# A change to a kernel

A Trainium2 kernel in raw Bass. Each change is traced through the code before it is run; then its result is given, and at the end why.

## The inputs

From the reference program:

~~~python
kernel_name = 'mk_vit_tower_postln_d1_tok_img256_r4_62a9c7'
~~~

The reference program's inputs, by name, type and shape:

~~~text
x: float32 [4, 3, 224, 224]
L0_tok_ln1_g: float32 [192]
L0_tok_ln1_b: float32 [192]
L0_tok_W1: float32 [192, 64]
L0_tok_b1: float32 [64]
L0_tok_ln2_g: float32 [64]
L0_tok_ln2_b: float32 [64]
L0_tok_Wp1: float32 [64, 64]
L0_tok_bp1: float32 [64]
L0_tok_lnp_g: float32 [64]
L0_tok_lnp_b: float32 [64]
L0_tok_Wp2: float32 [64, 64]
L0_tok_bp2: float32 [64]
L0_ffn_gate_w: float32 [64, 8]
L0_ffn_gate_b: float32 [8]
L0_ffn_w1: float32 [8, 64, 256]
L0_ffn_b1: float32 [8, 256]
L0_ffn_w2: float32 [8, 256, 64]
L0_ffn_b2: float32 [8, 64]
~~~

## The kernel

This version passes the check below. Parts that the changes do not touch are left out, as marked.

~~~python
from contextlib import ExitStack
import numpy as np
import concourse.bass as bass
from concourse import mybir
F32 = mybir.dt.float32
F16 = mybir.dt.float16
U32 = mybir.dt.uint32
I32 = mybir.dt.int32
ACT = mybir.ActivationFunctionType
ALU = mybir.AluOpType
AX = mybir.AxisListType
B, CH, IMG, PATCH = 4, 3, 224, 8
HP = IMG // PATCH
ROWS = B * HP
W = HP
D = 64
D2 = 2 * D
PD = CH * PATCH * PATCH
HALF = PD // 2
GW = 4
NB = W // GW
BLK = GW * ROWS
T = ROWS * W
COPIES = 3
E = 8
F = 256
FC = F // 128
CAP = -(-5 * COPIES * T // (4 * E))
KT_FULL = T // 128
KT_REST = T - KT_FULL * 128
KT = KT_FULL + 1
NPAIR = KT_FULL // 2 + 1
LAST = NPAIR - 1
LASTW = (NB - 1) * GW
EPS = 1e-5
NORM_EPS = 1e-12
BIG = 3.4028234663852886e38
INF_AS = 10000.0
SPLIT = 256.0
WTOP = 8192.0
C_IDENT, C_STACK, C_BASE, C_IMAGE, C_RAMP = 0, 128, 192, 192 + ROWS, 192 + 2 * ROWS
C_COLS = C_RAMP + E
def shape_constants():
    c = np.zeros((128, C_COLS), np.float32)
    c[:, C_IDENT:C_IDENT + 128] = np.eye(128)
    c[:, C_STACK:C_STACK + D] = np.tile(np.eye(D), (2, 1))
    b, hp = np.divmod(np.arange(ROWS), HP)
    before = COPIES * (b[:, None] < b[None, :]) + (b[:, None] == b[None, :]) * (hp[:, None] < hp[None, :])
    c[:ROWS, C_BASE:C_BASE + ROWS] = before
    c[:ROWS, C_IMAGE:C_IMAGE + ROWS] = b[:, None] == b[None, :]
    c[:, C_RAMP:C_RAMP + E] = E - np.arange(E)
    return c
def add(n, k):
    return n + k if k else n
def vit_layer(nc, consts, x, ln1_g, ln1_b, W1, b1, ln2_g, ln2_b, Wp1, bp1, lnp_g, lnp_b, Wp2, bp2,
              gate_w, gate_b, w1, eb1, w2, eb2, out):
    with ExitStack() as ctx:
        def sb(name, shape, dt=F32):
            return ctx.enter_context(nc.sbuf_tensor(name, shape, dt))
        def sem(name):
            return ctx.enter_context(nc.semaphore(name))
# ... lines 62 to 68 left out
        half_neg = sb("half_neg", [ROWS, W])
# ... lines 70 to 96 left out
        room = sb("room", [ROWS, 3 * W * D])
        def part(at, *shape):
            n, axes = 1, " ".join(f"a{i}" for i in range(len(shape)))
            for k in shape:
                n *= k
            return room[:, at:at + n].rearrange(f"p ({axes}) -> p {axes}", **{f"a{i}": k for i, k in enumerate(shape)})
# ... lines 103 to 109 left out
        QH = sb("QH", [128, T], F16)
        QL = sb("QL", [128, T], F16)
        KHL = sb("KHL", [128, KT * 128], F16)
        f2 = sb("f2", [128, KT_FULL + 1, D])
        NE = 3
# ... lines 115 to 117 left out
        h2dup = sb("h2dup", [ROWS, GW, 2, D])
        xcol = sb("xcol", [128, BLK])
        xhl = sb("xhl", [128, 2, BLK], F16)
# ... lines 121 to 124 left out
        ohT = sb("ohT", [GW * E, ROWS])
        oh_all = sb("oh_all", [ROWS, W, E])
        ohs_all = sb("ohs_all", [ROWS, W, E])
        yb_all = sb("yb_all", [ROWS, W, D])
        h2_all = sb("h2_all", [ROWS, W, D])
        hm = ew1s[:].rearrange("p e f -> p (e f)")[:, 0:4 * BLK].rearrange("p (n t) -> p n t", n=4)
        yt = part(0, 4, GW, 2, D)
        ya = part(8 * GW * D, 6, GW, D)
        pt = part(14 * GW * D, 4, GW, D)
        rest = part(18 * GW * D, 3, GW, D)
        zeros = sb("zeros", [ROWS, GW, D])
        mask = sb("mask", [ROWS, GW, D], I32)
        fin_small = sb("fin_small", [ROWS, 8, GW])
        fin_t = sb("fin_t", [ROWS, 4, GW, D])
        outcomes = img[:].rearrange("p q w r -> p (q w r)").rearrange("p (k w d) -> p k w d", k=3, d=D)
        ok_all, od_all = outcomes[:, 0], outcomes[:, 1]
# ... lines 141 to 147 left out
        pS = ctx.enter_context(nc.psum_tensor("pS", [128, 4, 512], F32))
        pR = ctx.enter_context(nc.psum_tensor("pR", [128, 4, 512], F32))
        pAV = pR[:, 0, 0:BLK]
        pY = [pR[0:ROWS, 1 + i, :].rearrange("p (w e d) -> p w e d", w=GW, e=2) for i in range(2)]
        pM = pR[:, 3, :]
        pA = pM[0:ROWS, 0:GW * D].rearrange("p (w d) -> p w d", d=D)
        pDen = pM[0:ROWS, GW * D:GW * D + GW]
        pLog = pM[0:ROWS, 0:GW * E].rearrange("p (w e) -> p w e", e=E)
        def pT(g):
            return pR[0:ROWS, g % 4, 0:GW * D].rearrange("p (w d) -> p w d", d=D)
# ... lines 158 to 162 left out
        dvf = sem("dvf")
        s_root_in, s_root = sem("s_root_in"), sem("s_root")
        s_proot_in, s_proot = sem("s_proot_in"), sem("s_proot")
        s_froot_in, s_froot = sem("s_froot_in"), sem("s_froot")
# ... lines 167 to 190 left out
        s_att = sem("s_att")
        s_pnum = sem("s_pnum")
        s_h2 = sem("s_h2")
        s_h2t = sem("s_h2t")
        s_xc = sem("s_xc")
        s_x16 = sem("s_x16")
        s_log = sem("s_log")
        s_lm = sem("s_lm")
        s_pe = sem("s_pe")
        s_ohp = sem("s_ohp")
        s_oht = sem("s_oht")
        s_ohtc = sem("s_ohtc")
        s_yb = sem("s_yb")
        s_route = sem("s_route")
        s_l1 = sem("s_l1")
        s_relu = sem("s_relu")
        s_l2 = sem("s_l2")
        s_part = sem("s_part")
        s_ysum = sem("s_ysum")
        pls = sem("pls")
# ... lines 211 to 216 left out
        def load_image(eng, b):
            for c in range(CH):
                dst = img[b * HP:(b + 1) * HP, c * PATCH:(c + 1) * PATCH].rearrange("p q w r -> p (q w r)")
                eng.dma_start(dst, img_src[b, :, c]).then_inc(ld_img, 16)
        @block.sync
        def _(sp):
            for b in (0, 1, 2, 3):
                load_image(sp, b)
            sp.dma_start(cst[:], consts).then_inc(ld_cst, 16)
            sp.dma_start(ew1[0:D], w1.rearrange("e d f -> d e f")).then_inc(ld_exp, 16)
            sp.dma_start(ew1[D:D2], w1.rearrange("e d f -> d e f")).then_inc(ld_exp, 16)
            sp.dma_start(ew2[:], w2.rearrange("e (c p) d -> p (e c) d", p=128)).then_inc(ld_exp2, 16)
            sp.dma_start(eb1r[:], eb1.rearrange("e (c p) -> (e c) p", p=128)).then_inc(ld_exp2, 16)
            for n, (w0, w1_) in enumerate(((0, LASTW), (LASTW, W))):
                for c in range(COPIES):
                    sp.wait_ge(s_out, n * COPIES + c + 1)
                    for b in range(B):
                        dst = out[b].rearrange("(c h w) d -> c h (w d)", c=COPIES, h=HP)[c]
                        src = o_all[b * HP:(b + 1) * HP, c, w0:w1_].rearrange("p w d -> p (w d)")
                        sp.dma_start(dst[:, w0 * D:w1_ * D], src).then_inc(st_out, 16)
            sp.wait_ge(st_out, 2 * 16 * COPIES * B)
        @block.gpsimd
        def _(pool):
            def row(v, n):
                return v.rearrange("(a n) -> a n", a=1).broadcast_to([128, n])
# ... lines 242 to 251 left out
            pool.dma_start(gbias[:], row(gate_b, E)).then_inc(ld_rows, 16)
            nc.gpsimd.memset(half_neg[:], -0.5).then_inc(zeroed, 1)
            nc.gpsimd.memset(ones_col[:], 1.0).then_inc(zeroed, 1)
            nc.gpsimd.memset(wp1d[:], 0.0).then_inc(zeroed, 1)
            nc.gpsimd.memset(wp2d[:], 0.0).then_inc(zeroed, 1)
            nc.gpsimd.memset(gwz[:], 0.0).then_inc(zeroed, 1)
            nc.gpsimd.memset(b2d[:], 0.0).then_inc(zeroed, 1)
            nc.gpsimd.memset(KHL[:, T:KT * 128], 0.0).then_inc(zeroed, 1)
            pool.wait_ge(zeroed, 7)
            nc.gpsimd.memset(f2[KT_REST:128, KT_FULL], 0.0).then_inc(zeroed, 1)
            pool.wait_ge(zeroed, 8)
            nc.gpsimd.memset(zeros[:], 0.0).then_inc(zeroed, 1)
            pool.wait_ge(zeroed, 9)
            pool.dma_start(wp1[:], Wp1).then_inc(ld_tok, 16)
# ... lines 266 to 274 left out
            for n in range(4):
                pool.wait_ge(s_root_in, n + 1)
                nc.gpsimd.tensor_tensor(small[:, 2 * n + 1], small[:, 2 * n], half_neg[:], ALU.pow).then_inc(s_root, 1)
                if n == 0:
                    pool.wait_ge(s_wmax_in, 1)
                    nc.gpsimd.partition_all_reduce(wmax[:, 1:2], wmax[:, 0:1], 128,
                                                   bass.bass_isa.ReduceOp.max).then_inc(s_wmax, 1)
            pool.wait_ge(s_wscale, 1)
            nc.gpsimd.tensor_scalar(ew1s[:], ew1[:], wmax[:, 4:5], None, ALU.mult).then_inc(s_wcut, 1)
            pool.wait_ge(s_wcut, 1)
            nc.gpsimd.tensor_copy(ew1h[:], ew1s[:]).then_inc(s_wcut, 1)
            pool.wait_ge(s_wcut, 2)
            nc.gpsimd.tensor_tensor(ew1l[:], ew1s[:], ew1h[:], ALU.subtract).then_inc(s_wcut, 1)
            def roots(n, src, dst, sin, sout):
                pool.wait_ge(sin, add(n, 1))
                nc.gpsimd.tensor_tensor(dst, src, half_neg[:, 0:GW], ALU.pow).then_inc(sout, 1)
            def post(j):
                roots(2 * j, ps_small[:, 1], ps_small[:, 2], s_proot_in, s_proot)
                roots(2 * j + 1, ps_small[:, 4], ps_small[:, 5], s_proot_in, s_proot)
            def experts(j):
                base = j * 13
                for p in range(4):
                    pool.wait_ge(s_part, add(j * 4, p + 3))
                    nc.gpsimd.tensor_tensor(ya[:, p], yt[:, p, :, 0], yt[:, p, :, 1], ALU.add).then_inc(pls, 1)
                    if p:
                        pool.wait_ge(pls, add(base, 2 * p))
                        first = ya[:, 0] if p == 1 else ya[:, 4]
                        nc.gpsimd.tensor_tensor(ya[:, 4], first, ya[:, p], ALU.add).then_inc(pls, 1)
                pool.wait_ge(pls, add(base, 7))
                nc.gpsimd.tensor_tensor(ya[:, 5], ya[:, 4], yb_all[:, bass.ds(j * GW, GW)], ALU.add).then_inc(pls, 1)
                y = ya[:, 5]
                pool.wait_ge(pls, add(base, 8))
                nc.gpsimd.tensor_tensor(ya[:, 0], y, zeros[:], ALU.mult).then_inc(pls, 1)
                nc.gpsimd.tensor_scalar(rest[:, 0], y, BIG, INF_AS, ALU.is_gt, ALU.mult).then_inc(pls, 1)
                nc.gpsimd.tensor_scalar(rest[:, 1], y, -BIG, -INF_AS, ALU.is_lt, ALU.mult).then_inc(pls, 1)
                pool.wait_ge(pls, add(base, 11))
                nc.gpsimd.tensor_tensor(rest[:, 0], rest[:, 0], rest[:, 1], ALU.add).then_inc(pls, 1)
                nc.gpsimd.tensor_scalar(mask[:], ya[:, 0], 0.0, -1.0, ALU.is_equal, ALU.mult).then_inc(pls, 1)
                pool.wait_ge(pls, add(base, 13))
                nc.gpsimd.tensor_tensor(rest[:, 2], rest[:, 0], h2_all[:, bass.ds(j * GW, GW)], ALU.add).then_inc(s_ysum, 1)
                roots(2 * j, fin_small[:, 1], fin_small[:, 2], s_froot_in, s_froot)
                roots(2 * j + 1, fin_small[:, 4], fin_small[:, 5], s_froot_in, s_froot)
            with pool.Fori(1, NB - 1) as j:
                post(j - 1)
                experts(j - 1)
            post(NB - 2)
            post(NB - 1)
            experts(NB - 2)
            experts(NB - 1)
        @block.scalar
        def _(act):
            for g in range(NB):
                act.wait_ge(s_tr, g + 1)
                if g >= 2:
                    act.wait_ge(s_mm, g - 1)
                nc.scalar.copy(xt[:, g % 2], pS[0:HALF, 2 * (g % 2):2 * (g % 2) + 2, 0:BLK]).then_inc(s_trc, 1)
            def copy_cols(n0, groups):
                for g in groups:
                    act.wait_ge(s_tr, n0 + g + 1)
                    act.wait_ge(s_mm, n0 + max(g - 1, 0))
                    nc.scalar.copy(cols[:, g % 2], pS[0:D2, g % 4, 0:2 * ROWS]).then_inc(s_trc, 1)
            def squares(n, src, dst):
                act.wait_ge(s_ev, n)
                nc.scalar.square(dst, src).then_inc(s_sq, 1)
            copy_cols(NB, range(4))
            squares(NB, ta[:], tb[:])
            copy_cols(NB, range(4, NB))
            squares(2 * NB, ta[:], tb[:])
            act.wait_ge(s_act, 1)
            nc.scalar.activation(tb[:], tc[:], ACT.Tanh, scale=0.5).then_inc(s_sq, 1)
            copy_cols(2 * NB, range(NB))
            squares(3 * NB, h_all[:], tb[:])
            for g in range(NB):
                act.wait_ge(s_ft, g + 1)
                nc.scalar.copy(QH[:, g * BLK:(g + 1) * BLK], pS[:, g % 4, 0:BLK]).then_inc(s_ftc, 1)
                nc.scalar.copy(fT[:, g * BLK:(g + 1) * BLK], pS[0:D, g % 4, 0:BLK]).then_inc(s_ftc, 1)
            for g in range(4):
                act.wait_ge(s_f2, g + 1)
                n = 8 if g < 3 else 1
                m = 128 if g < 3 else KT_REST
                nc.scalar.copy(f2[0:m, 8 * g:8 * g + n], pR[0:m, g, 0:n * D].rearrange("p (n d) -> p n d", d=D)).then_inc(s_f2c, 1)
            def exponentials(j, first, lone=False):
                for p in range(NPAIR):
                    act.wait_ge(s_S, add(j * NPAIR, p + 1))
                    if not (first and p < NE):
                        act.wait_ge(s_av, add(j * NPAIR, max(p + 1 - NE, 0)))
                        act.wait_ge(s_es, add(j * NPAIR, max(p + 1 - NE, 0)))
                    if p < LAST:
                        o, i = ex[:, p % NE], pS[:, 2 * (p % 2):2 * (p % 2) + 2, 0:BLK]
                    else:
                        o, i = ex[:, p % NE, 0], pS[:, 2 * (p % 2), 0:BLK]
                    nc.scalar.activation(o, i, ACT.Exp, scale=1.0 / (SPLIT * SPLIT)).then_inc(s_exp, 1)
                    if p == 9 and not first:
                        gate_exp(j - 1)
                act.wait_ge(s_av, add(j * NPAIR, NPAIR))
                if not first:
                    act.wait_ge(s_pnum, j)
                nc.scalar.copy(att[:], pAV).then_inc(s_att, 1)
            def gate_exp(j):
                act.wait_ge(s_lm, add(j, 1))
                nc.scalar.activation(lg[:, 3], lg[:, 2], ACT.Exp).then_inc(s_pe, 1)
            def relus(j, next_gate=None):
                for c in range(E * FC):
                    act.wait_ge(s_l1, add(j * E * FC, c + 1))
                    act.wait_ge(s_l2, add(j * E, c // FC + 1))
                    nc.scalar.activation(hm[:, c % 4], pS[:, c % 4, 0:BLK], ACT.Relu, bias=eb1s[:, c:c + 1]).then_inc(s_relu, 1)
                    if next_gate is not None and c == 11:
                        gate_exp(next_gate)
            act.wait_ge(s_wscale, 1)
            exponentials(0, True)
            with act.Fori(1, NB - 1) as j:
                exponentials(j, False)
                relus(j - 1)
            exponentials(NB - 1, False)
            relus(NB - 2, NB - 1)
            relus(NB - 1)
        @block.tensor
        def _(pe):
            MM = pe.matmul
# ... lines 394 to 401 left out
            def tokenize(g):
                pe.wait_ge(s_xn, g + 1)
                if g >= 2:
                    pe.wait_ge(s_trc, g - 1)
                for w in range(GW):
                    for c in range(2):
                        i = pe.transpose(pS[0:HALF, 2 * (g % 2) + c, w * ROWS:(w + 1) * ROWS],
                                         xn[:, g * GW + w, c * HALF:(c + 1) * HALF], ident[0:ROWS, 0:ROWS])
                i.then_inc(s_tr, 1)
            def project(g):
                pe.wait_ge(s_trc, g + 1)
                if g == 3:
                    pe.wait_ge(s_biasc, 1)
                if g >= 4:
                    pe.wait_ge(s_ev, g - 3)
                for w in range(GW):
                    for c in range(2):
                        i = MM(pT(g)[:, w], xt[:, g % 2, c, w * ROWS:(w + 1) * ROWS], w1g[:, c],
                               start=(c == 0), stop=(c == 1))
                i.then_inc(s_mm, 1)
# ... lines 422 to 460 left out
            for k in range(KT_FULL + 1):
# ... lines 462 to 464 left out
                if k % 8 == 7 or k == KT_FULL:
                    i.then_inc(s_f2, 1)
            def scores(j, first, p):
                if p < 2:
                    if not first:
                        pe.wait_ge(s_exp, j * NPAIR)
                else:
                    pe.wait_ge(s_exp, add(j * NPAIR, p - 1))
                tiles = 2 if p < LAST else 1
                for t in range(tiles):
# ... lines 475 to 478 left out
                i.then_inc(s_S, 1)
            def values(j, first, p):
                pe.wait_ge(s_exp, add(j * NPAIR, p + 1))
                if p == 0 and not first:
                    pe.wait_ge(s_att, j)
                if p < LAST:
                    for t in range(2):
                        i = MM(pR[t * D:(t + 1) * D, 0, 0:BLK], f2[:, 2 * p + t], ex[:, p % NE, t],
                               start=(p == 0), stop=(p == LAST - t))
                else:
                    i = MM(pR[0:D, 0, 0:BLK], f2[:, 2 * p], ex[:, p % NE, 0],
                           start=False, stop=True)
                i.then_inc(s_av, 1)
            def post_sums(j):
                pe.wait_ge(s_es, add(j * NPAIR, NPAIR))
                pe.wait_ge(s_att, add(j, 1))
                if isinstance(j, int):
                    pe.wait_ge(s_route, j)
                for w in range(GW):
                    q = slice(w * ROWS, (w + 1) * ROWS)
                    for t in range(2):
                        MM(pDen[:, w:w + 1], esum[:, t, q], ones_col[:], start=(t == 0), stop=(t == 1))
                for w in range(GW):
                    q = slice(w * ROWS, (w + 1) * ROWS)
                    i = MM(pA[:, w], att[:, q], cst[:, C_STACK:C_STACK + D], start=True, stop=True)
                i.then_inc(s_pnum, 1)
            def post_cols(j):
                pe.wait_ge(s_h2, add(j, 1))
                for w in range(GW):
                    i = pe.transpose(pM[:, w * ROWS:(w + 1) * ROWS], h2dup[:, w].rearrange("p a d -> p (a d)"),
                                     ident[0:ROWS, 0:ROWS])
                i.then_inc(s_h2t, 1)
            def post_gate(j):
                pe.wait_ge(s_x16, add(j, 1))
                for w in range(GW):
                    i = MM(pLog[:, w], xcol[:, w * ROWS:(w + 1) * ROWS], gwz[:], start=True, stop=True)
                i.then_inc(s_log, 1)
            def post_turn(j):
                pe.wait_ge(s_ohp, add(j, 1))
                pe.transpose(pM[0:GW * E, 0:ROWS], lgo[:].rearrange("p w e -> p (w e)"),
                             ident[0:ROWS, 0:ROWS]).then_inc(s_oht, 1)
            def post_b2(j):
                pe.wait_ge(s_ohtc, add(j, 1))
                MM(pA.rearrange("p w d -> p (w d)"), ohT[:], b2d[:].rearrange("p w d -> p (w d)"),
                   start=True, stop=True).then_inc(s_yb, 1)
            def attention(j, first):
                for p in range(NPAIR + 1):
                    if p < NPAIR:
                        scores(j, first, p)
                    if p:
                        values(j, first, p - 1)
                    if not first:
                        if p == 0:
                            post_sums(j - 1)
                        if p == 6:
                            post_cols(j - 1)
                        if p == 8:
                            post_gate(j - 1)
                        if p == 11:
                            post_turn(j - 1)
                        if p == 12:
                            post_b2(j - 1)
            def hidden(j, c, slot):
                if c >= 4:
                    pe.wait_ge(s_relu, add(j * E * FC, c - 3))
                o = pS[:, c % 4, 0:BLK]
                e, k = c // FC, (c % FC) * 128
                MM(o, ew1h[:, e, k:k + 128], xhl[:, slot], start=True, stop=False)
                MM(o, ew1l[:, e, k:k + 128], xhl[:, slot], start=False, stop=True).then_inc(s_l1, 1)
            def outputs(j, e):
                pe.wait_ge(s_relu, add(j * E * FC, FC * e + FC))
                if e % 2 == 0:
                    pe.wait_ge(s_part, add(j * 4, e // 2 + 1))
                for w in range(GW):
                    for c in range(FC):
                        i = MM(pY[(e // 2) % 2][:, w, e % 2], hm[:, (FC * e + c) % 4, w * ROWS:(w + 1) * ROWS],
                               ew2[:, FC * e + c], start=(c == 0), stop=(c == FC - 1))
                i.then_inc(s_l2, 1)
            def queue_bases():
                pe.wait_ge(s_cnt_in, 1)
                MM(pM[0:ROWS, 0:E], cst[0:ROWS, C_BASE:C_BASE + ROWS], rk_small[:, 0], start=True, stop=True)
                MM(pM[0:ROWS, E:2 * E], cst[0:ROWS, C_IMAGE:C_IMAGE + ROWS], rk_small[:, 0],
                   start=True, stop=True).then_inc(s_cnt, 1)
            def experts(j, last_post=False, slot=0):
                j_is_last = slot == 1
                pe.wait_ge(s_exp, NPAIR * NB if j_is_last else add(j * NPAIR, 2 * NPAIR))
                if j_is_last:
                    pe.wait_ge(s_relu, j * E * FC)
                pe.wait_ge(s_x16, add(j, 1))
                for e in range(E + 1):
                    if e < E:
                        for c in range(FC):
                            hidden(j, FC * e + c, slot)
                    if e:
                        outputs(j, e - 1)
                    if last_post:
                        if e == 0:
                            post_sums(NB - 1)
                        if e == 4:
                            post_cols(NB - 1)
                        if e == 5:
                            post_gate(NB - 1)
                        if e == 7:
                            post_turn(NB - 1)
                        if e == 8:
                            post_b2(NB - 1)
                    if j_is_last and e == 1:
                        queue_bases()
            pe.wait_ge(s_khl, 2)
            pe.wait_ge(zeroed, 8)
            pe.wait_ge(s_f2c, 4)
            attention(0, True)
            pe.wait_ge(s_wcut, 3)
            with pe.Fori(1, NB - 1) as j:
                attention(j, False)
                experts(j - 1)
            attention(NB - 1, False)
            experts(NB - 2, last_post=True)
            experts(NB - 1, slot=1)
        @block.vector
        def _(dve):
            V = nc.vector
            class Steps:
                def __init__(self, s, base=0):
                    self.s, self.base, self.n = s, base, 0
                def __call__(self, ins):
                    self.n += 1
                    ins.then_inc(self.s, 1)
                    dve.wait_ge(self.s, add(self.base, self.n))
            step = Steps(dv)
            def bc(ap, n=D):
                return ap.unsqueeze(ap.ndim).broadcast_to([*ap.shape, n])
            def rows(v, n):
                return v.unsqueeze(1).broadcast_to([ROWS, n, v.shape[-1]])
# ... lines 613 to 659 left out
            for w in range(W):
                i = V.tensor_scalar(xn[:, w].rearrange("p (a r) -> p a r", r=PATCH), img[:, :, w, :],
                                    small[:, 8, w:w + 1], small[:, 1, w:w + 1], ALU.subtract, ALU.mult)
                if w % GW == GW - 1:
                    i.then_inc(s_xn, 1)
            def root(n, ssq, scale, eps):
                step(V.tensor_scalar(small[:, 2 * n], ssq, scale, eps, ALU.mult, ALU.add))
                dve.sem_inc(s_root_in, 1)
                dve.wait_ge(s_root, n + 1)
            dve.wait_ge(ld_exp, 32)
            V.tensor_reduce(wmax[:, 0:1], ew1[:].rearrange("p e f -> p (e f)"), AX.X, ALU.max,
                            apply_absolute_value=True).then_inc(s_wmax_in, 1)
            for g in range(NB):
                dve.wait_ge(s_mm, g + 1)
# ... lines 674 to 714 left out
            for g in range(NB):
                q = slice(g * BLK, (g + 1) * BLK)
                dve.wait_ge(s_ftc, 2 * (g + 1))
                V.tensor_tensor(QL[:, q], pS[:, g % 4, 0:BLK], QH[:, q], ALU.subtract).then_inc(s_ql, 1)
            dve.wait_ge(s_ql, NB)
            V.tensor_copy(KHL[0:D, 0:T], QH[0:D]).then_inc(s_khl, 1)
            V.tensor_copy(KHL[D:D2, 0:T], QL[D:D2]).then_inc(s_khl, 1)
            NPOST = 29
            def post_steps(j, at):
                s = Steps(dvp, j * NPOST)
                s.n = at
                return s
            def post_norm(j, s):
                blk = bass.ds(j * GW, GW)
                dve.wait_ge(s_pnum, add(j, 1))
                s(V.reciprocal(ps_small[:, 0], pDen))
                s(V.tensor_scalar(ps_small[:, 0], ps_small[:, 0], 0.2, None, ALU.mult))
                s(V.tensor_tensor(pt[:, 0], pA, bc(ps_small[:, 0]), ALU.mult))
                s(V.scalar_tensor_tensor(pt[:, 1], f_all[:, blk], 0.8, pt[:, 0], ALU.mult, ALU.add))
                s(V.tensor_tensor(pt[:, 2], pt[:, 1], pt[:, 1], ALU.mult))
                V.tensor_reduce(ps_small[:, 1], pt[:, 2], AX.X, ALU.add).then_inc(s_proot_in, 1)
            def post_center(j, s):
                blk = bass.ds(j * GW, GW)
                dve.wait_ge(s_proot, add(j * 2, 1))
                s(V.tensor_scalar(ps_small[:, 3], ps_small[:, 2], 1.0 / (NORM_EPS * SPLIT), None, ALU.min))
                s(V.tensor_tensor(pt[:, 0], pt[:, 1], bc(ps_small[:, 3]), ALU.mult))
                s(V.tensor_tensor(pt[:, 1], pt[:, 0], h_all[:, blk], ALU.add))
                s(V.tensor_reduce(ps_small[:, 6], pt[:, 1], AX.X, ALU.add))
                s(V.scalar_tensor_tensor(pt[:, 2], bc(ps_small[:, 6]), -1.0 / D, pt[:, 1], ALU.mult, ALU.add))
                s(V.tensor_tensor(pt[:, 3], pt[:, 2], pt[:, 2], ALU.mult))
                s(V.tensor_reduce(ps_small[:, 7], pt[:, 3], AX.X, ALU.add))
                V.tensor_scalar(ps_small[:, 4], ps_small[:, 7], 1.0 / D, EPS, ALU.mult, ALU.add).then_inc(s_proot_in, 1)
            def post_h2(j, s):
                dve.wait_ge(s_proot, add(j * 2, 2))
                s(V.tensor_tensor(h2dup[:, :, 0], pt[:, 2], bc(ps_small[:, 5]), ALU.mult))
                s(V.tensor_copy(h2dup[:, :, 1], h2dup[:, :, 0]))
                dve.sem_inc(s_h2, 1)
                s(V.tensor_copy(h2_all[:, bass.ds(j * GW, GW)], h2dup[:, :, 0]))
            def post_split(j, s, slot):
                dve.wait_ge(s_h2t, add(j, 1))
                s(V.tensor_copy(xcol[:], pM[:, 0:BLK]))
                s(V.tensor_scalar(xhl[:, slot], xcol[:], SPLIT, None, ALU.mult))
                s(V.scalar_tensor_tensor(xhl[D:D2, slot], xcol[D:D2], SPLIT, xhl[D:D2, slot],
                                         ALU.mult, ALU.subtract))
                dve.sem_inc(s_x16, 1)
            def post_route(j, s):
                blk = bass.ds(j * GW, GW)
                dve.wait_ge(s_log, add(j, 1))
                s(V.tensor_tensor(lg[:, 0], pLog, rows(gbias[0:ROWS], GW), ALU.add))
                s(V.tensor_reduce(ps_small[:, 8], lg[:, 0], AX.X, ALU.max))
                s(V.tensor_tensor(lg[:, 2], lg[:, 0], bc(ps_small[:, 8], E), ALU.subtract))
                dve.sem_inc(s_lm, 1)
                s(V.tensor_tensor(lg[:, 1], lg[:, 0], bc(ps_small[:, 8], E), ALU.is_ge))
                s(V.tensor_tensor(lg[:, 0], lg[:, 1], rows(cst[0:ROWS, C_RAMP:C_RAMP + E], GW), ALU.mult))
                s(V.tensor_reduce(ps_small[:, 9], lg[:, 0], AX.X, ALU.max))
                s(V.tensor_tensor(oh_all[:, blk], lg[:, 0], bc(ps_small[:, 9], E), ALU.is_equal))
            def post_weight(j, s):
                blk = bass.ds(j * GW, GW)
                dve.wait_ge(s_pe, add(j, 1))
                s(V.tensor_reduce(ps_small[:, 10], lg[:, 3], AX.X, ALU.add))
                s(V.reciprocal(ps_small[:, 11], ps_small[:, 10]))
                s(V.tensor_tensor(lgo[:], oh_all[:, blk], bc(ps_small[:, 11], E), ALU.mult))
                dve.sem_inc(s_ohp, 1)
                s(V.tensor_scalar(ohs_all[:, blk], lgo[:], wmax[0:ROWS, 6:7], None, ALU.mult))
            def post_turned(j, s):
                dve.wait_ge(s_oht, add(j, 1))
                V.tensor_copy(ohT[:], pM[0:GW * E, 0:ROWS]).then_inc(s_ohtc, 1)
            def post_yb(j, s):
                dve.wait_ge(s_yb, add(j, 1))
                V.tensor_copy(yb_all[:, bass.ds(j * GW, GW)], pA).then_inc(s_route, 1)
                assert s.n == NPOST
            def sums(j, first):
                for p in range(NPAIR):
                    dve.wait_ge(s_exp, add(j * NPAIR, p + 1))
                    if p == 0:
                        if not first:
                            dve.wait_ge(s_pnum, j)
                        i = V.tensor_copy(esum[:], ex[:, 0])
                    else:
                        dve.wait_ge(s_es, add(j * NPAIR, p))
                        if p < LAST:
                            i = V.tensor_tensor(esum[:], esum[:], ex[:, p % NE], ALU.add)
                        else:
                            i = V.tensor_tensor(esum[0:KT_REST, 0], esum[0:KT_REST, 0],
                                                ex[0:KT_REST, p % NE, 0], ALU.add)
                    i.then_inc(s_es, 1)
                    if not first:
                        if p == 0:
                            s = post_steps(j - 1, 0)
                            post_norm(j - 1, s)
                        if p == 2:
                            post_center(j - 1, s)
                        if p == 4:
                            post_h2(j - 1, s)
                        if p == 6:
                            post_split(j - 1, s, 0)
                        if p == 8:
                            post_route(j - 1, s)
                        if p == 10:
                            post_weight(j - 1, s)
                        if p == 11:
                            post_turned(j - 1, s)
                if not first:
                    post_yb(j - 1, s)
            NFIN = 12
            def combine(j, p):
                dve.wait_ge(s_l2, add(j * E, 2 * p + 4))
                w = ohs_all[:, bass.ds(j * GW, GW), 2 * p:2 * p + 2]
                V.tensor_tensor(yt[:, p], pY[p % 2], bc(w), ALU.mult).then_inc(s_part, 1)
            def last_norm(s, src, k):
                s(V.tensor_reduce(fin_small[:, 6], src, AX.X, ALU.add))
                s(V.scalar_tensor_tensor(fin_t[:, k], bc(fin_small[:, 6]), -1.0 / D, src, ALU.mult, ALU.add))
                s(V.tensor_tensor(fin_t[:, 3], fin_t[:, k], fin_t[:, k], ALU.mult))
                s(V.tensor_reduce(fin_small[:, 7], fin_t[:, 3], AX.X, ALU.add))
                V.tensor_scalar(fin_small[:, 1 + 3 * k], fin_small[:, 7], 1.0 / D, EPS,
                                ALU.mult, ALU.add).then_inc(s_froot_in, 1)
            def finish(j):
                blk = bass.ds(j * GW, GW)
                s = Steps(dvf, j * NFIN)
                h2 = h2_all[:, blk]
                dve.wait_ge(s_ysum, add(j, 1))
                y = ya[:, 5]
                s(V.tensor_tensor(fin_t[:, 2].bitcast(I32), y.bitcast(I32), mask[:], ALU.bitwise_and))
                s(V.tensor_tensor(fin_t[:, 2], fin_t[:, 2], rest[:, 2], ALU.add))
                last_norm(s, fin_t[:, 2], 0)
                last_norm(s, h2, 1)
                dve.wait_ge(s_froot, add(j * 2, 1))
                s(V.tensor_tensor(ok_all[:, blk], fin_t[:, 0], bc(fin_small[:, 2]), ALU.mult))
                dve.wait_ge(s_froot, add(j * 2, 2))
                s(V.tensor_tensor(od_all[:, blk], fin_t[:, 1], bc(fin_small[:, 5]), ALU.mult))
                assert s.n == NFIN
            step(V.memset(ones_run[:], 1.0))
            sums(0, True)
            with dve.Fori(1, NB - 1) as j:
                sums(j, False)
                for p in range(4):
                    combine(j - 1, p)
                finish(j - 1)
            sums(NB - 1, False)
            last, s = NB - 1, post_steps(NB - 1, 0)
            post_norm(last, s)
            combine(NB - 2, 0)
            post_center(last, s)
            post_h2(last, s)
            combine(NB - 2, 1)
            post_split(last, s, 1)
            post_route(last, s)
            post_weight(last, s)
            combine(NB - 2, 2)
            post_turned(last, s)
            combine(NB - 2, 3)
            post_yb(last, s)
            step(V.tensor_copy(ohe[:], oh_all[:].rearrange("p w e -> p e w")))
            step(V.tensor_reduce(rk_small[:, 0], ohe[:], AX.X, ALU.add))
            dve.sem_inc(s_cnt_in, 1)
            step(V.tensor_tensor_scan(pre[:].rearrange("p e w -> p (e w)"), ones_run[:],
                                      ohe[:].rearrange("p e w -> p (e w)"), 0.0, ALU.mult, ALU.add))
            finish(NB - 2)
            dve.wait_ge(s_cnt, 1)
            step(V.tensor_copy(rk_small[:, 1:3].rearrange("p a e -> p (a e)"), pM[0:ROWS, 0:2 * E]))
            step(V.tensor_tensor(rk_small[:, 1, 1:E], rk_small[:, 1, 1:E], pre[:, 0:E - 1, W - 1], ALU.subtract))
            step(V.tensor_tensor(rk[:, 0], pre[:].rearrange("p e w -> p w e"), rows(rk_small[:, 1], W), ALU.add))
# ... lines 877 to 880 left out
            for c in range(COPIES):
                step(V.scalar_tensor_tensor(rkw[:, 2], rkw[:, 1], float(c), rkw[:, 0], ALU.mult, ALU.add))
                step(V.tensor_scalar(kept[:, c], rkw[:, 2], float(CAP), None, ALU.is_le))
            def choose(c, q):
                step(V.tensor_copy(o_all[:, c, q], od_all[:, q]))
                V.copy_predicated(o_all[:, c, q], bc(kept[:, c, q].bitcast(U32)), ok_all[:, q]).then_inc(s_out, 1)
            ahead = slice(0, LASTW)
            combine(last, 0)
            for c in range(COPIES):
                choose(c, ahead)
                combine(last, c + 1)
            finish(last)
            for c in range(COPIES):
                choose(c, slice(LASTW, W))
_INS = ['x', 'L0_tok_ln1_g', 'L0_tok_ln1_b', 'L0_tok_W1', 'L0_tok_b1', 'L0_tok_ln2_g', 'L0_tok_ln2_b',
        'L0_tok_Wp1', 'L0_tok_bp1', 'L0_tok_lnp_g', 'L0_tok_lnp_b', 'L0_tok_Wp2', 'L0_tok_bp2',
        'L0_ffn_gate_w', 'L0_ffn_gate_b', 'L0_ffn_w1', 'L0_ffn_b1', 'L0_ffn_w2', 'L0_ffn_b2']
def kernel(**inputs):
    import concourse.bacc as bacc
    from concourse.bass_utils import run_bass_kernel_spmd as run
    nc = bacc.Bacc("TRN2", target_bir_lowering=False, num_devices=1)
    arrays = {"in_shape_constants": shape_constants()}
    arrays.update({f"in_{n}": np.ascontiguousarray(inputs[n]) for n in _INS})
    args = [nc.dram_tensor(n, a.shape, mybir.dt.from_np(a.dtype), kind="ExternalInput").ap()
            for n, a in arrays.items()]
    out = nc.dram_tensor("out_h", (B, COPIES * HP * W, D), F32, kind="ExternalOutput").ap()
    vit_layer(nc, *args, out)
    r = run(nc, [arrays], core_ids=[0])
    return r.results[0]["out_h"]
~~~

## The check

Each version is built for the chip and then run in the instruction-level simulator with its race detector on. The run must end, and the outputs must be finite and agree with the reference within bounds. A version can fail by a data race, a semaphore race, a deadlock, NaN or inf, wrong values, a read of memory that it has not written, or a refusal by the build. The simulator fills memory that was never written with NaN and refuses most reads of bytes that still belong to an earlier tile.

## Change 1, to the kernel above

~~~diff
--- before.py
+++ after.py
@@ -191,8 +191,9 @@
         s_att = sem("s_att")
         s_pnum = sem("s_pnum")
         s_h2 = sem("s_h2")
+        s_h2d = sem("s_h2d")
         s_h2t = sem("s_h2t")
-        s_xc = sem("s_xc")
+        s_xh = sem("s_xh")
         s_x16 = sem("s_x16")
         s_log = sem("s_log")
         s_lm = sem("s_lm")
@@ -291,7 +292,7 @@
             def post(j):
                 roots(2 * j, ps_small[:, 1], ps_small[:, 2], s_proot_in, s_proot)
                 roots(2 * j + 1, ps_small[:, 4], ps_small[:, 5], s_proot_in, s_proot)
-            def experts(j):
+            def expert_sums(j):
                 base = j * 13
                 for p in range(4):
                     pool.wait_ge(s_part, add(j * 4, p + 3))
@@ -300,8 +301,11 @@
                         pool.wait_ge(pls, add(base, 2 * p))
                         first = ya[:, 0] if p == 1 else ya[:, 4]
                         nc.gpsimd.tensor_tensor(ya[:, 4], first, ya[:, p], ALU.add).then_inc(pls, 1)
+                pool.wait_ge(s_route, add(j, 1))
                 pool.wait_ge(pls, add(base, 7))
                 nc.gpsimd.tensor_tensor(ya[:, 5], ya[:, 4], yb_all[:, bass.ds(j * GW, GW)], ALU.add).then_inc(pls, 1)
+            def finite(j):
+                base = j * 13
                 y = ya[:, 5]
                 pool.wait_ge(pls, add(base, 8))
                 nc.gpsimd.tensor_tensor(ya[:, 0], y, zeros[:], ALU.mult).then_inc(pls, 1)
@@ -312,15 +316,30 @@
                 nc.gpsimd.tensor_scalar(mask[:], ya[:, 0], 0.0, -1.0, ALU.is_equal, ALU.mult).then_inc(pls, 1)
                 pool.wait_ge(pls, add(base, 13))
                 nc.gpsimd.tensor_tensor(rest[:, 2], rest[:, 0], h2_all[:, bass.ds(j * GW, GW)], ALU.add).then_inc(s_ysum, 1)
-                roots(2 * j, fin_small[:, 1], fin_small[:, 2], s_froot_in, s_froot)
-                roots(2 * j + 1, fin_small[:, 4], fin_small[:, 5], s_froot_in, s_froot)
-            with pool.Fori(1, NB - 1) as j:
+            def last_roots(j):
+                pool.wait_ge(s_froot_in, add(j, 1))
+                nc.gpsimd.tensor_tensor(fin_small[:, 2:4], fin_small[:, 0:2],
+                                        half_neg[:, 0:2 * GW].rearrange("p (k w) -> p k w", k=2),
+                                        ALU.pow).then_inc(s_froot, 1)
+            def stage(j):
                 post(j - 1)
-                experts(j - 1)
+                finite(j - 2)
+                last_roots(j - 2)
+                expert_sums(j - 1)
+            post(0)
+            expert_sums(0)
+            with pool.Fori(2, NB - 1) as j:
+                stage(j)
             post(NB - 2)
+            finite(NB - 3)
+            last_roots(NB - 3)
             post(NB - 1)
-            experts(NB - 2)
-            experts(NB - 1)
+            expert_sums(NB - 2)
+            finite(NB - 2)
+            last_roots(NB - 2)
+            expert_sums(NB - 1)
+            finite(NB - 1)
+            last_roots(NB - 1)
         @block.scalar
         def _(act):
             for g in range(NB):
@@ -364,29 +383,51 @@
                     else:
                         o, i = ex[:, p % NE, 0], pS[:, 2 * (p % 2), 0:BLK]
                     nc.scalar.activation(o, i, ACT.Exp, scale=1.0 / (SPLIT * SPLIT)).then_inc(s_exp, 1)
+                    if p == 6 and not first:
+                        double_h2(j - 1)
                     if p == 9 and not first:
-                        gate_exp(j - 1)
+                        copy_columns(j - 1, 0)
                 act.wait_ge(s_av, add(j * NPAIR, NPAIR))
                 if not first:
                     act.wait_ge(s_pnum, j)
                 nc.scalar.copy(att[:], pAV).then_inc(s_att, 1)
+            def double_h2(j):
+                act.wait_ge(s_h2, add(j, 1))
+                nc.scalar.copy(h2_all[:, bass.ds(j * GW, GW)], h2dup[:, :, 0]).then_inc(s_h2d, 1)
+                nc.scalar.copy(h2dup[:, :, 1], h2dup[:, :, 0]).then_inc(s_h2d, 1)
+            def copy_columns(j, slot):
+                act.wait_ge(s_h2t, add(j, 1))
+                nc.scalar.copy(xcol[:], pM[:, 0:BLK]).then_inc(s_xh, 1)
+                nc.scalar.activation(xhl[:, slot], pM[:, 0:BLK], ACT.Copy, scale=SPLIT).then_inc(s_xh, 1)
             def gate_exp(j):
                 act.wait_ge(s_lm, add(j, 1))
                 nc.scalar.activation(lg[:, 3], lg[:, 2], ACT.Exp).then_inc(s_pe, 1)
-            def relus(j, next_gate=None):
+            def relus(j, last_post=False):
                 for c in range(E * FC):
                     act.wait_ge(s_l1, add(j * E * FC, c + 1))
                     act.wait_ge(s_l2, add(j * E, c // FC + 1))
                     nc.scalar.activation(hm[:, c % 4], pS[:, c % 4, 0:BLK], ACT.Relu, bias=eb1s[:, c:c + 1]).then_inc(s_relu, 1)
-                    if next_gate is not None and c == 11:
-                        gate_exp(next_gate)
+                    if c == 1:
+                        gate_exp(j)
+                    if c == 5:
+                        act.wait_ge(s_oht, add(j, 1))
+                        nc.scalar.copy(ohT[:], pM[0:GW * E, 0:ROWS]).then_inc(s_ohtc, 1)
+                    if c == 7:
+                        act.wait_ge(s_yb, add(j, 1))
+                        nc.scalar.copy(yb_all[:, bass.ds(j * GW, GW)], pA).then_inc(s_route, 1)
+                    if c == 11 and last_post:
+                        double_h2(NB - 1)
+                    if c == 14 and last_post:
+                        copy_columns(NB - 1, 1)
             act.wait_ge(s_wscale, 1)
             exponentials(0, True)
-            with act.Fori(1, NB - 1) as j:
+            exponentials(1, False)
+            relus(0)
+            with act.Fori(2, NB - 1) as j:
                 exponentials(j, False)
                 relus(j - 1)
             exponentials(NB - 1, False)
-            relus(NB - 2, NB - 1)
+            relus(NB - 2, last_post=True)
             relus(NB - 1)
         @block.tensor
         def _(pe):
@@ -492,7 +533,7 @@
             def post_sums(j):
                 pe.wait_ge(s_es, add(j * NPAIR, NPAIR))
                 pe.wait_ge(s_att, add(j, 1))
-                if isinstance(j, int):
+                if not (isinstance(j, int) and j == 0):
                     pe.wait_ge(s_route, j)
                 for w in range(GW):
                     q = slice(w * ROWS, (w + 1) * ROWS)
@@ -503,7 +544,7 @@
                     i = MM(pA[:, w], att[:, q], cst[:, C_STACK:C_STACK + D], start=True, stop=True)
                 i.then_inc(s_pnum, 1)
             def post_cols(j):
-                pe.wait_ge(s_h2, add(j, 1))
+                pe.wait_ge(s_h2d, add(j * 2, 2))
                 for w in range(GW):
                     i = pe.transpose(pM[:, w * ROWS:(w + 1) * ROWS], h2dup[:, w].rearrange("p a d -> p (a d)"),
                                      ident[0:ROWS, 0:ROWS])
@@ -530,14 +571,10 @@
                     if not first:
                         if p == 0:
                             post_sums(j - 1)
-                        if p == 6:
+                        if p == 8:
                             post_cols(j - 1)
-                        if p == 8:
+                        if p == NPAIR:
                             post_gate(j - 1)
-                        if p == 11:
-                            post_turn(j - 1)
-                        if p == 12:
-                            post_b2(j - 1)
             def hidden(j, c, slot):
                 if c >= 4:
                     pe.wait_ge(s_relu, add(j * E * FC, c - 3))
@@ -555,6 +592,7 @@
                                ew2[:, FC * e + c], start=(c == 0), stop=(c == FC - 1))
                 i.then_inc(s_l2, 1)
             def queue_bases():
+                pe.wait_ge(s_route, NB)
                 pe.wait_ge(s_cnt_in, 1)
                 MM(pM[0:ROWS, 0:E], cst[0:ROWS, C_BASE:C_BASE + ROWS], rk_small[:, 0], start=True, stop=True)
                 MM(pM[0:ROWS, E:2 * E], cst[0:ROWS, C_IMAGE:C_IMAGE + ROWS], rk_small[:, 0],
@@ -571,25 +609,27 @@
                             hidden(j, FC * e + c, slot)
                     if e:
                         outputs(j, e - 1)
+                    if e == 2:
+                        post_turn(j)
+                    if e == 3:
+                        post_b2(j)
                     if last_post:
-                        if e == 0:
+                        if e == 4:
                             post_sums(NB - 1)
-                        if e == 4:
+                        if e == 7:
                             post_cols(NB - 1)
-                        if e == 5:
+                        if e == 8:
                             post_gate(NB - 1)
-                        if e == 7:
-                            post_turn(NB - 1)
-                        if e == 8:
-                            post_b2(NB - 1)
-                    if j_is_last and e == 1:
+                    if j_is_last and e == 4:
                         queue_bases()
             pe.wait_ge(s_khl, 2)
             pe.wait_ge(zeroed, 8)
             pe.wait_ge(s_f2c, 4)
             attention(0, True)
             pe.wait_ge(s_wcut, 3)
-            with pe.Fori(1, NB - 1) as j:
+            attention(1, False)
+            experts(0)
+            with pe.Fori(2, NB - 1) as j:
                 attention(j, False)
                 experts(j - 1)
             attention(NB - 1, False)
@@ -719,7 +759,7 @@
             dve.wait_ge(s_ql, NB)
             V.tensor_copy(KHL[0:D, 0:T], QH[0:D]).then_inc(s_khl, 1)
             V.tensor_copy(KHL[D:D2, 0:T], QL[D:D2]).then_inc(s_khl, 1)
-            NPOST = 29
+            NPOST = 25
             def post_steps(j, at):
                 s = Steps(dvp, j * NPOST)
                 s.n = at
@@ -747,13 +787,9 @@
             def post_h2(j, s):
                 dve.wait_ge(s_proot, add(j * 2, 2))
                 s(V.tensor_tensor(h2dup[:, :, 0], pt[:, 2], bc(ps_small[:, 5]), ALU.mult))
-                s(V.tensor_copy(h2dup[:, :, 1], h2dup[:, :, 0]))
                 dve.sem_inc(s_h2, 1)
-                s(V.tensor_copy(h2_all[:, bass.ds(j * GW, GW)], h2dup[:, :, 0]))
             def post_split(j, s, slot):
-                dve.wait_ge(s_h2t, add(j, 1))
-                s(V.tensor_copy(xcol[:], pM[:, 0:BLK]))
-                s(V.tensor_scalar(xhl[:, slot], xcol[:], SPLIT, None, ALU.mult))
+                dve.wait_ge(s_xh, add(j * 2, 2))
                 s(V.scalar_tensor_tensor(xhl[D:D2, slot], xcol[D:D2], SPLIT, xhl[D:D2, slot],
                                          ALU.mult, ALU.subtract))
                 dve.sem_inc(s_x16, 1)
@@ -776,12 +812,6 @@
                 s(V.tensor_tensor(lgo[:], oh_all[:, blk], bc(ps_small[:, 11], E), ALU.mult))
                 dve.sem_inc(s_ohp, 1)
                 s(V.tensor_scalar(ohs_all[:, blk], lgo[:], wmax[0:ROWS, 6:7], None, ALU.mult))
-            def post_turned(j, s):
-                dve.wait_ge(s_oht, add(j, 1))
-                V.tensor_copy(ohT[:], pM[0:GW * E, 0:ROWS]).then_inc(s_ohtc, 1)
-            def post_yb(j, s):
-                dve.wait_ge(s_yb, add(j, 1))
-                V.tensor_copy(yb_all[:, bass.ds(j * GW, GW)], pA).then_inc(s_route, 1)
                 assert s.n == NPOST
             def sums(j, first):
                 for p in range(NPAIR):
@@ -806,17 +836,12 @@
                             post_center(j - 1, s)
                         if p == 4:
                             post_h2(j - 1, s)
-                        if p == 6:
+                        if p == 10:
                             post_split(j - 1, s, 0)
-                        if p == 8:
-                            post_route(j - 1, s)
-                        if p == 10:
-                            post_weight(j - 1, s)
-                        if p == 11:
-                            post_turned(j - 1, s)
                 if not first:
-                    post_yb(j - 1, s)
-            NFIN = 12
+                    post_route(j - 1, s)
+                    return s
+            NFIN = 13
             def combine(j, p):
                 dve.wait_ge(s_l2, add(j * E, 2 * p + 4))
                 w = ohs_all[:, bass.ds(j * GW, GW), 2 * p:2 * p + 2]
@@ -826,50 +851,60 @@
                 s(V.scalar_tensor_tensor(fin_t[:, k], bc(fin_small[:, 6]), -1.0 / D, src, ALU.mult, ALU.add))
                 s(V.tensor_tensor(fin_t[:, 3], fin_t[:, k], fin_t[:, k], ALU.mult))
                 s(V.tensor_reduce(fin_small[:, 7], fin_t[:, 3], AX.X, ALU.add))
-                V.tensor_scalar(fin_small[:, 1 + 3 * k], fin_small[:, 7], 1.0 / D, EPS,
-                                ALU.mult, ALU.add).then_inc(s_froot_in, 1)
-            def finish(j):
+                return V.tensor_scalar(fin_small[:, k], fin_small[:, 7], 1.0 / D, EPS, ALU.mult, ALU.add)
+            def finish_center(j):
+                s = Steps(dvf, j * NFIN)
+                dve.wait_ge(s_ysum, add(j, 1))
+                s(V.tensor_tensor(fin_t[:, 2].bitcast(I32), ya[:, 5].bitcast(I32), mask[:], ALU.bitwise_and))
+                s(V.tensor_tensor(fin_t[:, 2], fin_t[:, 2], rest[:, 2], ALU.add))
+                s(last_norm(s, fin_t[:, 2], 0))
+                last_norm(s, h2_all[:, bass.ds(j * GW, GW)], 1).then_inc(s_froot_in, 1)
+                return s
+            def finish(j, s):
                 blk = bass.ds(j * GW, GW)
-                s = Steps(dvf, j * NFIN)
-                h2 = h2_all[:, blk]
-                dve.wait_ge(s_ysum, add(j, 1))
-                y = ya[:, 5]
-                s(V.tensor_tensor(fin_t[:, 2].bitcast(I32), y.bitcast(I32), mask[:], ALU.bitwise_and))
-                s(V.tensor_tensor(fin_t[:, 2], fin_t[:, 2], rest[:, 2], ALU.add))
-                last_norm(s, fin_t[:, 2], 0)
-                last_norm(s, h2, 1)
-                dve.wait_ge(s_froot, add(j * 2, 1))
+                dve.wait_ge(s_froot, add(j, 1))
                 s(V.tensor_tensor(ok_all[:, blk], fin_t[:, 0], bc(fin_small[:, 2]), ALU.mult))
-                dve.wait_ge(s_froot, add(j * 2, 2))
-                s(V.tensor_tensor(od_all[:, blk], fin_t[:, 1], bc(fin_small[:, 5]), ALU.mult))
+                s(V.tensor_tensor(od_all[:, blk], fin_t[:, 1], bc(fin_small[:, 3]), ALU.mult))
                 assert s.n == NFIN
             step(V.memset(ones_run[:], 1.0))
             sums(0, True)
-            with dve.Fori(1, NB - 1) as j:
-                sums(j, False)
-                for p in range(4):
-                    combine(j - 1, p)
-                finish(j - 1)
-            sums(NB - 1, False)
-            last, s = NB - 1, post_steps(NB - 1, 0)
+            s = sums(1, False)
+            post_weight(0, s)
+            for p in range(4):
+                combine(0, p)
+            with dve.Fori(2, NB - 1) as j:
+                s = sums(j, False)
+                post_weight(j - 1, s)
+                f = finish_center(j - 2)
+                combine(j - 1, 0)
+                combine(j - 1, 1)
+                finish(j - 2, f)
+                combine(j - 1, 2)
+                combine(j - 1, 3)
+            last = NB - 1
+            s = sums(last, False)
+            post_weight(last - 1, s)
+            f = finish_center(last - 2)
+            combine(last - 1, 0)
+            finish(last - 2, f)
+            combine(last - 1, 1)
+            s = post_steps(last, 0)
             post_norm(last, s)
-            combine(NB - 2, 0)
             post_center(last, s)
+            combine(last - 1, 2)
             post_h2(last, s)
-            combine(NB - 2, 1)
+            combine(last - 1, 3)
             post_split(last, s, 1)
             post_route(last, s)
             post_weight(last, s)
-            combine(NB - 2, 2)
-            post_turned(last, s)
-            combine(NB - 2, 3)
-            post_yb(last, s)
             step(V.tensor_copy(ohe[:], oh_all[:].rearrange("p w e -> p e w")))
             step(V.tensor_reduce(rk_small[:, 0], ohe[:], AX.X, ALU.add))
             dve.sem_inc(s_cnt_in, 1)
             step(V.tensor_tensor_scan(pre[:].rearrange("p e w -> p (e w)"), ones_run[:],
                                       ohe[:].rearrange("p e w -> p (e w)"), 0.0, ALU.mult, ALU.add))
-            finish(NB - 2)
+            combine(last, 0)
+            f = finish_center(last - 1)
+            finish(last - 1, f)
             dve.wait_ge(s_cnt, 1)
             step(V.tensor_copy(rk_small[:, 1:3].rearrange("p a e -> p (a e)"), pM[0:ROWS, 0:2 * E]))
             step(V.tensor_tensor(rk_small[:, 1, 1:E], rk_small[:, 1, 1:E], pre[:, 0:E - 1, W - 1], ALU.subtract))
@@ -885,11 +920,10 @@
                 step(V.tensor_copy(o_all[:, c, q], od_all[:, q]))
                 V.copy_predicated(o_all[:, c, q], bc(kept[:, c, q].bitcast(U32)), ok_all[:, q]).then_inc(s_out, 1)
             ahead = slice(0, LASTW)
-            combine(last, 0)
             for c in range(COPIES):
+                combine(last, c + 1)
                 choose(c, ahead)
-                combine(last, c + 1)
-            finish(last)
+            finish(last, finish_center(last))
             for c in range(COPIES):
                 choose(c, slice(LASTW, W))
 _INS = ['x', 'L0_tok_ln1_g', 'L0_tok_ln1_b', 'L0_tok_W1', 'L0_tok_b1', 'L0_tok_ln2_g', 'L0_tok_ln2_b',
~~~

### Trace

1. The diff, hunk by hunk.
- Semaphores: `s_h2d` and `s_xh` added, `s_xc` removed.
- Pool: `experts` splits into `expert_sums` (`yt`, `ya`, `yb_all`, new `s_route` wait), `finite` (`rest`, `mask`, `s_ysum`) and `last_roots` (one pow, `fin_small[:, 0:2]` to `[:, 2:4]`). The last two run one block late. The loop starts at 2 and the tail is new.
- ACT: takes over the copies into `h2_all`, `h2dup[:, :, 1]`, `xcol`, `xhl`, `ohT` and `yb_all`. `gate_exp` moves to relu c = 1.
- PE: `post_sums` waits on `s_route` in the loop too; `post_cols` waits on `s_h2d`; `post_cols`/`post_gate` move to p = 8/13; `post_turn`/`post_b2` move into `experts` at e = 2/3; `queue_bases` moves to e = 4 with an `s_route` wait. All of these use `pM` (`pR` bank 3).
- DVE: `NPOST` 25, `NFIN` 13; `post_turned` and `post_yb` removed; `finish` split; loop and tail reordered, with `combine(last, 0)` moved earlier.

2. Constants: NB = 7, T = 3136, KT_FULL = 24, NPAIR = 13. Pool waits for `s_part` at `j * 4 + p + 3` after combine p, and DVE waits for `s_l2` at `2 * p + 4` after outputs 2p + 1, so both counts carry an offset of 2. The lines that set the offsets, and parts of the layer body and `scores`, are left out.

3. Step counts. Post: norm 5, center 7, h2 1, split 1, route 7, weight 4, total 25. Finish: 2 + 4 + 1 + 4 + 2 = 13. Both asserts hold. `pls` still gets 8 + 5 = 13 a block.

4. Operands. ScalarE reads `pM` in PSUM and writes SBUF, which is legal; Pool touches SBUF only. `half_neg[:, 0:8]` lies within its 28 columns. `last_norm` writes `fin_small[:, 0]` and `[:, 1]` before `s_froot_in`, and `finish` reads `[:, 2]` and `[:, 3]`, which `last_roots` writes.

5. Can the attention phase of trip j hang (j = 2, and likewise 5, 6)? DVE `post_h2` follows sums p = 4 and needs exp 4. PE `post_cols` at p = 8 finds `s_h2d`; ACT `copy_columns` after exp 9 finds `s_h2t`; DVE `post_split` at p = 10 finds `s_xh`; PE `post_gate` at p = 13 finds `s_x16`. The chain runs forward only.

6. Expert phase. `gate_exp` at c = 1 needs `s_lm` from `post_route`, which depends on `post_gate` alone. `post_weight` then raises `s_ohp` for `post_turn` (e = 2). ACT copies `ohT` at c = 5, whose hidden matmul was issued at e = 2; `post_b2` follows at e = 3 and the `yb_all` copy at c = 7. `outputs(j, 4)` needs combine 0, which follows `finish_center(j - 1)`; that needs Pool `finite`, whose inputs are a block old. No cycle.

7. Tail hang? `post_sums(6)` at e = 4 of `experts(5)` needs `s_route` 6, from c = 7. `combine(5, 2)` needs `outputs(5, 5)`, hence relus 10 and 11, and `double_h2(6)` sits after relu 11. `post_cols(6)` at e = 7 follows `outputs(5, 6)` (relus 12, 13), and `copy_columns` sits after relu 14. `combine(5, 3)` needs `outputs(5, 7)`, issued before `post_gate(6)`. `s_cnt` comes at e = 4 of `experts(6)`, after `outputs(6, 3)`, whose `s_part` need of 26 is met by `combine(5, 3)`. The run can end.

8. Bank 3 hand-offs. Each PE write waits for the last reader: `post_sums` on `s_route`, `post_cols` on `s_h2d` (after `post_norm`), `post_gate` on `s_x16` (after `s_xh`), `post_turn` on `s_ohp` (after `post_route`), `post_b2` on `s_ohtc`, `queue_bases` on `pe.wait_ge(s_route, NB)`. ACT and DVE reads are always separated by such a PE step.

9. Moved SBUF copies. The Trainium skill ("PSUM — Partial Sum Buffer") states that matmuls start and complete in program order. So `s_h2t` covers the earlier reads of `xcol` and `xhl` slot 0; block 6 uses slot 1 while `experts(5)` reads slot 0. `s_oht` covers the previous `post_b2` read of `ohT`, and `s_pnum` covers the previous reads of `h2dup`. `yb_all` reaches Pool through the new `s_route` wait, and `h2_all` by `s_h2d`, PE, `s_yb`, `s_route`.

10. Pool buffers. `expert_sums(j - 1)` overwrites `ya[:, 5]`, which `finish_center(j - 2)` reads; `last_roots(j - 2)` stands between and waits on `s_froot_in`. The same wait guards `mask` and `rest` for the next `finite`, in the tail too.

11. `yt`: `combine` writes `yt[:, p]`, and Pool reads it in `tensor_tensor(ya[:, p], yt[:, p, :, 0], yt[:, p, :, 1], ALU.add)`. There is one slot per p, reused each block. What stops the next block's write from passing that read? `combine` itself waits only on `s_l2`. In trip j = 2, `finish_center(0)` waits for `s_ysum` ≥ 1, from `finite(0)`, which follows `expert_sums(0)` through the `pls` waits; `combine(1, 0)` comes after it. Trip 5 and `combine(5, 0)` (after `finish_center(4)`) are guarded alike.

12. Block 6 differs. The new order is `combine(last, 0)`, then `f = finish_center(last - 1)`. So `combine(6, 0)` writes `yt[:, 0]` before DVE waits for `s_ysum` ≥ 6. The reader at risk is `expert_sums(5)`, p = 0. Is there another path from that read to the write?
- Pool's tail runs `post(5)`, `finite(4)`, `last_roots(4)`, `post(6)`, `expert_sums(5)`.
- DVE's waits on Pool in its block code so far reach `s_ysum` 5, `s_froot` 5 and `s_proot` 14, all raised before `expert_sums(5)` starts.
- `combine(6, 0)` waits for `s_l2` ≥ 52, from `outputs(6, 1)`. PE's printed waits on Pool are `zeroed` and `s_wcut`; ACT has none in its block loop.
- Only Pool waits on `pls`.

The guard used to be `finish(NB - 2)`, which stood ahead of `combine(last, 0)`. Now nothing orders Pool's read of block 5's `yt[:, 0]` before DVE's write for block 6.

13. Remaining places. `combine(6, 1..3)` follow `finish_center(5)` and are ordered. `choose(c, ahead)` follows `finish(5)`, and the last `choose` calls follow `finish(6)`. Every new wait names a count raised by one engine, by its compute instructions alone or by `sem_inc` alone, so no semaphore race shows.

14. Weighing. No build refusal, hang or earlier race was found. The write-after-read on `yt[:, 0]` lacks an ordering edge on every schedule. Pool probably reads long before the write, so the values may be right, but the pair is unordered, and the race detector is expected to report it at `combine(6, 0)`.

Verdict before the run: it fails with a data race (chance of passing: 7 in 100).

### Result

The version failed with a data race.

~~~text
RaceCondition: Single-core race (core 0)
WRITE(room) without proper synchronization with prior op READ(room) which is Pool instruction #145, but this WRITE is only synchronized with Pool instructions through #144.
Prior Instruction I-293 :  PL TensorTensor wait:S[s_part]>=23 out=[dt.float32@room_set+2048:[[5376, 112], [1, 256]]] in=[dt.float32@room_set:[[5376, 112], [128, 4], [1, 64]], dt.float32@room_set+64:[[5376, 112], [128, 4], [1, 64]]] op=AluOpType.add  update:S[pls]++1
Current Instruction I-3393 : DVE TensorTensor wait:S[s_l2]>=52 out=[dt.float32@room_set:[[5376, 112], [1, 512]]] in=[dt.float32@pR_set+512:[[2048, 112], [1, 512]], dt.float32@ohs_all_set+192:[[224, 112], [8, 4], [1, 2], [0, 64]]] op=AluOpType.mult  update:S[s_part]++1
~~~

## Trying a fix

Step 12 found it: Pool instruction #145 is `expert_sums(5)` at p = 0 (`s_part` >= 23), and I-3393 is `combine(6, 0)` (`s_l2` >= 52), both on `yt[:, 0]` in `room`. The write must follow the `s_ysum` >= 6 wait inside `finish_center(last - 1)`.

~~~diff
--- before.py
+++ after.py
@@ -903,6 +903,6 @@
             step(V.tensor_tensor_scan(pre[:].rearrange("p e w -> p (e w)"), ones_run[:],
                                       ohe[:].rearrange("p e w -> p (e w)"), 0.0, ALU.mult, ALU.add))
+            f = finish_center(last - 1)
             combine(last, 0)
-            f = finish_center(last - 1)
             finish(last - 1, f)
             dve.wait_ge(s_cnt, 1)
~~~

`finite(5)` raises `s_ysum` to 6 after the `pls` waits that cover every block 5 read of `yt`, so all of block 6's writes are ordered. The risk is a hang, but `finish_center(5)` needs only `s_part` 26 and `s_route` 6, and `queue_bases` precedes `outputs(6, 4)`, the first to need `combine(6, 0)`. Step totals stay. A hidden fault, perhaps in left-out buffer aliases, is the main doubt. Chance of passing: 89 in 100.

The patched version passed the check.

The run confirms that, in the simulator, waiting for `s_ysum` ≥ 6 ahead of `combine(last, 0)` closes the race without a hang; the patched version was not run on a chip. It cures the fault and gives up only the early start of `combine(6, 0)`. "needs only `s_part` 26 and `s_route` 6" is false: Pool's order also needs `s_proot_in` 14 and `s_froot_in` 5, both already raised by DVE.

## Why change 1 failed

An overwrite of bytes that another engine reads needs a semaphore path from the last reader. The rule comes from the message and the code. Before the change, `finish(NB - 2)` held the `s_ysum` wait ahead of `combine(last, 0)`. The Trainium skill ("Trainium Architecture — The Big Picture") says engines synchronize only through semaphores, so a chip has the same hazard; a late Pool read would sum block 6's data (not run).

The trace in hindsight. The forecast was right, and step 12 decided it. One detail of step 7 is false: `outputs` waits on `s_part` only for even `e`, so the need of 26 (6·4 + 1 + 1) belongs to `outputs(6, 2)`, not `outputs(6, 3)`; `combine(5, 3)` still meets it, and the step's conclusion stands. Step 2 rested on left-out lines for the offset of 2, which the printed waits 23 and 52 agree with. Step 12's list of PE's waits on Pool covered printed lines only; the message's "through #144" settles that no hidden path covers the read. The trace named no second fault, and the patched version, differing by one swap of two lines, showed none in the simulator. Step 14's guess that values may be right is not run.

To carry over. When a change moves a write ahead of a step that holds a cross-engine wait, check each reused buffer it overwrites for a remaining semaphore path from the last reader, since that step's position may have been the only guard. A hand-unrolled tail needs this check apart from the loop body.
